# A change to a kernel

A Trainium2 kernel in Tile. Each change is traced through the code before it is run; then its result is given, and at the end why.

## The kernel

This version passes the check below.

~~~python
from contextlib import ExitStack
import concourse.bass as bass
import concourse.tile as tile
from concourse import mybir
from concourse.masks import make_identity, make_upper_triangular
from concourse._compat import with_exitstack
FP = mybir.dt.float32
I32 = mybir.dt.int32
AF = mybir.ActivationFunctionType
ALU = mybir.AluOpType
AX = mybir.AxisListType
@with_exitstack
def kernel_body(
    ctx: ExitStack,
    tc: tile.TileContext,
    x: bass.AP,
    w_qkva: bass.AP,
    gamma: bass.AP,
    router_w: bass.AP,
    w0: bass.AP,
    w1: bass.AP,
    wo: bass.AP,
    out: bass.AP,
):
    nc = tc.nc
    P = 128
    B, N, D = x.shape
    NE, _, H = w0.shape
    KC = D // P
    G, S = B, N
    CAP = (int(2.0 * S / NE) + 3) // 4 * 4
    NH = CAP // P
    U = 512
    UT = U // P
    UPG = S // U
    TPG = S // P
    NC_H = -(-H // P)
    HS = [min(P, H - c * P) for c in range(NC_H)]
    HF = H // P
    EPS = 1e-5
    GB = 2
    NB = G // GB
    T = GB * TPG
    UB = GB * UPG
    NS = -(-NC_H // 2)
    SW = [min(2 * P, H - s * 2 * P) for s in range(NS)]
    const = ctx.enter_context(tc.tile_pool(name="const", bufs=1))
    wpool = ctx.enter_context(tc.tile_pool(name="weights", bufs=8))
    pa = ctx.enter_context(tc.tile_pool(name="tokens", bufs=1))
    pg = ctx.enter_context(tc.tile_pool(name="gate", bufs=1))
    route = ctx.enter_context(tc.tile_pool(name="route", bufs=2))
    pb = ctx.enter_context(tc.tile_pool(name="experts", bufs=2))
    dram = ctx.enter_context(tc.tile_pool(name="dram", bufs=1, space=bass.MemoryType.DRAM))
    psum = ctx.enter_context(tc.tile_pool(name="psum", bufs=1, space=bass.MemoryType.PSUM))
    def ps_h(name):
        return psum.tile([P, 512], FP, tag="ps_h", name=name, bufs=4)
    def ps_y(name):
        return psum.tile([P, 512], FP, tag="ps_y", name=name, bufs=2)
    def ps_a(name):
        return psum.tile([P, 512], FP, tag="ps_a", name=name, bufs=2)
    gam = const.tile([P, KC], FP, tag="gam", name="gam")
    nc.scalar.dma_start(gam, gamma.rearrange("(c p) -> p c", p=P))
    wr = const.tile([P, KC, NE], FP, tag="wr", name="wr")
    nc.scalar.dma_start(wr, router_w.rearrange("(c p) e -> p c e", p=P))
    wq_sb = pa.tile([P, 3 * KC, D], FP, tag="wq_sb", name="wq_sb")
    nc.scalar.dma_start(wq_sb, w_qkva.rearrange("(c p) d -> p c d", p=P))
    def load_x(u):
        b, hf = divmod(u, UPG)
        t = pa.tile([P, UT, D], FP, tag="xt", name=f"xt{u}", bufs=4)
        nc.sync.dma_start(t, x[b, hf * U : (hf + 1) * U, :].rearrange("(i p) d -> p i d", p=P))
        return t
    def load_w(b, e, s):
        lo, w = s * 2 * P, SW[s]
        a = wpool.tile([P, 2, KC, 2 * P], FP, tag="w01", name=f"w01_{b}_{e}_{s}")
        nc.sync.dma_start(a[:, 0, :, :w], w0[e, :, lo : lo + w].rearrange("(k p) h -> p k h", p=P))
        nc.sync.dma_start(a[:, 1, :, :w], w1[e, :, lo : lo + w].rearrange("(k p) h -> p k h", p=P))
        return a
    def load_wo(b, e, s):
        lo, w = s * 2 * P, SW[s]
        o = wpool.tile([P, 2, D], FP, tag="wo", name=f"wo_{b}_{e}_{s}")
        if w == 2 * P:
            nc.sync.dma_start(o, wo[e, lo : lo + w, :].rearrange("(c p) d -> p c d", p=P))
        else:
            nc.sync.dma_start(o[:w, 0, :], wo[e, lo : lo + w, :])
        return o
    def load_expert(b, e):
        return [load_w(b, e, s) for s in range(NS)], [load_wo(b, e, s) for s in range(NS)]
    xts = {u: load_x(u) for u in range(3)}
    ident = const.tile([P, P], FP, tag="ident", name="ident")
    make_identity(nc, ident)
    before = const.tile([P, P], FP, tag="before", name="before")
    make_upper_triangular(nc, before, val=1.0, diag=False)
    ones = const.tile([P, P], FP, tag="ones", name="ones")
    nc.gpsimd.memset(ones, 1.0)
    slots = const.tile([P, CAP], FP, tag="slots", name="slots")
    nc.gpsimd.iota(slots, pattern=[[1, CAP]], base=0, channel_multiplier=0,
                   allow_small_or_imprecise_dtypes=True)
    desc = const.tile([P, NE], FP, tag="desc", name="desc")
    nc.gpsimd.iota(desc, pattern=[[-1, NE]], base=NE, channel_multiplier=0,
                   allow_small_or_imprecise_dtypes=True)
    rows = const.tile([P, TPG], FP, tag="rows", name="rows")
    nc.gpsimd.iota(rows, pattern=[[P, TPG]], base=0, channel_multiplier=1,
                   allow_small_or_imprecise_dtypes=True)
    powers = const.tile([P, 2, UT], FP, tag="powers", name="powers")
    nc.gpsimd.memset(powers[:, 0, :], -0.5)
    nc.gpsimd.memset(powers[:, 1, :], 0.5)
    wT = const.tile([P, KC, 3 * D], FP, tag="wT", name="wT")
    for k in range(KC):
        for half in range(2):
            pw = ps_h(f"pw_{k}_{half}")
            for c in range(3):
                nc.tensor.transpose(
                    pw[:, c * P : (c + 1) * P],
                    wq_sb[:, half * 3 + c, k * P : (k + 1) * P],
                    ident,
                )
            nc.vector.tensor_scalar(
                wT[:, k, half * 3 * P : (half + 1) * 3 * P], pw[:, : 3 * P],
                gam[:, k : k + 1], None, ALU.mult,
            )
    xn_d = [dram.tile([S, D], FP, tag=f"xn{g}", name=f"xn{g}") for g in range(G)]
    y_d = [dram.tile([NE * CAP, D], FP, tag=f"y{g}", name=f"y{g}") for g in range(G)]
    x1_d = [dram.tile([U, D], FP, tag=f"x1{u}", name=f"x1{u}") for u in range(G * UPG)]
    logits, gates, yrow, tok = {}, {}, {}, {}
    def moments(src, nm):
        st = pa.tile([P, UT, 6], FP, tag="bst", name=f"bst_{nm}", bufs=2)
        mv = pa.tile([P, UT, 2], FP, tag="bmv", name=f"bmv_{nm}", bufs=2)
        for i in range(UT):
            nc.vector.bn_stats(st[:, i, :], src[:, i, :])
            nc.vector.bn_aggr(mv[:, i, :], st[:, i, :])
        rs = pa.tile([P, UT], FP, tag="brs", name=f"brs_{nm}", bufs=2)
        nc.gpsimd.tensor_scalar(rs, mv[:, :, 1], EPS, None, ALU.add)
        nc.gpsimd.tensor_tensor(rs, rs, powers[:, 0, :], ALU.pow)
        return mv, rs
    def scale_rows(dst, src, mv, rs):
        for i in range(UT):
            nc.vector.tensor_scalar(
                dst[:, i, :], src[:, i, :], mv[:, i, 0:1], rs[:, i : i + 1],
                ALU.subtract, ALU.mult,
            )
    def to_channels(dst, src, nm, ps):
        for k in range(KC):
            pt = ps(f"pt_{nm}_{k}")
            for i in range(UT):
                nc.tensor.transpose(
                    pt[:, i * P : (i + 1) * P], src[:, i, k * P : (k + 1) * P], ident
                )
            nc.scalar.copy(dst[:, k, :], pt)
    carry = {}
    def unit_steps(u, ps_1, ps_2):
        b, hf = divmod(u, UPG)
        t = {}
        def norms():
            if u not in xts:
                xts[u] = load_x(u)
            xt = xts[u]
            mv, rs = moments(xt, f"a{u}")
            rn = pa.tile([P, UT], FP, tag="rn", name=f"rn_{u}", bufs=2)
            nc.gpsimd.tensor_tensor(rn, mv[:, :, 1], powers[:, 1, :], ALU.pow)
            nc.gpsimd.tensor_tensor(rn, rn, rs, ALU.mult)
            nc.gpsimd.tensor_scalar(rn, rn, float(D) ** 0.5, 1e-12, ALU.mult, ALU.max)
            nc.vector.reciprocal(rn, rn)
            nc.vector.scalar_tensor_tensor(rs, rs, float(D) ** 0.5, rn, ALU.mult, ALU.mult)
            h = pa.tile([P, UT, D], FP, tag="h", name=f"h_{u}", bufs=2)
            scale_rows(h, xt, mv, rs)
            t["h"] = h
        def h_channels():
            t["hT"] = pa.tile([P, KC, U], FP, tag="hT", name=f"hT_{u}", bufs=2)
            to_channels(t["hT"], t["h"], f"h{u}", ps_1)
            t["oT"] = pa.tile([P, KC, U], FP, tag="oT", name=f"oT_{u}")
        def project(c, nm):
            pp = ps_2(f"p{nm}_{u}_{c}")
            for k in range(KC):
                nc.tensor.matmul(
                    pp, lhsT=wT[:, k, c * P : (c + 1) * P], rhs=t["hT"][:, k, :],
                    start=(k == 0), stop=(k == KC - 1),
                )
            return pp
        def gate_a(c):
            ap = project(2 * KC + c, "a")
            t["at", c] = pa.tile([P, U], FP, tag="at", name=f"at_{u}_{c}", bufs=2)
            nc.scalar.activation(t["at", c], ap, AF.Sigmoid)
        def scan(c):
            kvp = project(KC + c, "kv")
            y = pa.tile([P, U], FP, tag=f"y{c}", name=f"y_{u}_{c}", bufs=2)
            first = 0.0 if hf == 0 else carry[c][:, U - 1 : U]
            nc.vector.tensor_tensor_scan(y, t["at", c], kvp, first, ALU.mult, ALU.add)
            carry[c] = y
        def mix(c):
            qp = project(c, "q")
            nc.vector.tensor_tensor(t["oT"][:, c, :], qp, carry[c], ALU.mult)
        def to_tokens(j):
            po = ps_1(f"po_{u}_{j}")
            for i in range(2):
                for c in range(KC):
                    nc.tensor.transpose(
                        po[:, i * D + c * P : i * D + (c + 1) * P],
                        t["oT"][:, c, (2 * j + i) * P : (2 * j + i + 1) * P],
                        ident,
                    )
            xs = xts[u][:, 2 * j : 2 * j + 2, :].rearrange("p i d -> p (i d)")
            nc.vector.tensor_tensor(xs, po, xs, ALU.add)
        def second_norm():
            xt = xts.pop(u)
            nc.sync.dma_start(x1_d[u].rearrange("(i p) d -> p i d", p=P), xt)
            mv, rs = moments(xt, f"f{u}")
            xn = pa.tile([P, UT, D], FP, tag="xn", name=f"xn_{u}", bufs=2)
            scale_rows(xn, xt, mv, rs)
            nc.sync.dma_start(
                xn_d[b][hf * U : (hf + 1) * U, :].rearrange("(i p) d -> p i d", p=P), xn
            )
            t["xn"] = xn
        def x_channels():
            t["xnT"] = pa.tile([P, KC, U], FP, tag="xnT", name=f"xnT_{u}")
            to_channels(t["xnT"], t["xn"], f"x{u}", ps_1)
        def router():
            blk, ub = divmod(u, UB)
            if ub == 0:
                logits[blk] = route.tile([P, T, NE], FP, tag="logits", name=f"logits{blk}", bufs=1)
            pl = ps_1(f"pl_{u}")
            for i in range(UT):
                for k in range(KC):
                    nc.tensor.matmul(
                        pl[:, i * NE : (i + 1) * NE],
                        lhsT=t["xnT"][:, k, i * P : (i + 1) * P], rhs=wr[:, k, :],
                        start=(k == 0), stop=(k == KC - 1),
                    )
            nc.scalar.copy(
                logits[blk][:, ub * UT : (ub + 1) * UT, :].rearrange("p i e -> p (i e)"),
                pl[:, : UT * NE],
            )
        first = [norms, h_channels]
        mixer = [f for c in range(KC) for f in (
            lambda c=c: gate_a(c), lambda c=c: scan(c), lambda c=c: mix(c))]
        mixer += [lambda: to_tokens(0), lambda: to_tokens(1)]
        return first, mixer, [second_norm, x_channels, router]
    def gate_steps(n):
        V = nc.vector
        tt = V.tensor_tensor
        v = {}
        def over_e(a):
            return a.unsqueeze(2).to_broadcast([P, T, NE])
        def ten(tag, shape):
            v[tag] = pg.tile(shape, FP, tag=tag, name=f"{tag}_{n}")
            return v[tag]
        def softmax():
            gates[n] = route.tile([P, 2, T], FP, tag="gates", name=f"gates{n}", bufs=2)
            yrow[n] = route.tile([P, 2, T], I32, tag="yrow", name=f"yrow{n}", bufs=2)
            tok[n] = route.tile([P, GB, NH, NE], I32, tag="tok", name=f"tok{n}", bufs=2)
            L = logits[n]
            raw = ten("raw", [P, T, NE])
            red = ten("red", [P, T])
            V.tensor_reduce(red, L, AX.X, ALU.max)
            tt(raw, L, over_e(red), ALU.subtract)
            nc.scalar.activation(raw, raw, AF.Exp)
            V.tensor_reduce(red, raw, AX.X, ALU.add)
            V.reciprocal(red, red)
            tt(raw, raw, over_e(red), ALU.mult)
        def top2():
            raw = v["raw"]
            gt = ten("gt", [P, 2, T])
            ms = ten("ms", [P, 2, T])
            m = ten("m", [P, 2, T, NE])
            sc = ten("sc", [P, T, NE])
            for r in range(2):
                V.tensor_reduce(gt[:, r, :], raw, AX.X, ALU.max)
                tt(sc, raw, over_e(gt[:, r, :]), ALU.is_equal)
                tt(sc, sc, desc.unsqueeze(1).to_broadcast([P, T, NE]), ALU.mult)
                V.tensor_reduce(ms[:, r, :], sc, AX.X, ALU.max)
                tt(m[:, r], sc, over_e(ms[:, r, :]), ALU.is_equal)
                if r == 0:
                    V.tensor_scalar(sc, m[:, 0], -1.0, 1.0, ALU.mult, ALU.add)
                    tt(raw, raw, sc, ALU.mult)
        def counts():
            m = v["m"]
            mg = m.rearrange("p r (g j) e -> p r g j e", g=GB)
            mc = ten("mc", [P, 2, GB, TPG + 1, NE])
            V.memset(mc[:, :, :, 0, :], 0.0)
            for j in range(TPG):
                tt(mc[:, :, :, j + 1, :], mc[:, :, :, j, :], mg[:, :, :, j, :], ALU.add)
            pos_ps = ps_a(f"pos_{n}")[:, : 2 * T * NE]
            v["pos_ps"] = pos_ps
            nc.tensor.matmul(pos_ps, lhsT=before, rhs=m.rearrange("p r t e -> p (r t e)"),
                             start=True, stop=False)
            nc.tensor.matmul(pos_ps, lhsT=ones, rhs=mc[:, :, :, :TPG, :], start=False, stop=True)
            cnt_ps = ps_a(f"cnt_{n}")
            nc.tensor.matmul(cnt_ps[:, : GB * NE], lhsT=ones, rhs=mc[:, 0, :, TPG, :],
                             start=True, stop=True)
            cnt = ten("cnt", [P, GB, NE])
            V.tensor_scalar(cnt.rearrange("p g e -> p (g e)"), cnt_ps[:, : GB * NE],
                            float(CAP), None, ALU.min)
        def places():
            m, cnt, gt, ms = v["m"], v["cnt"], v["gt"], v["ms"]
            pm = ten("pm", [P, 2, T, NE])
            pv = v["pos_ps"].rearrange("p (r t e) -> p r t e", r=2, e=NE)
            tt(pm[:, 0], pv[:, 0], m[:, 0], ALU.mult)
            tt(
                pm[:, 1].rearrange("p (g j) e -> p g j e", g=GB),
                pv[:, 1].rearrange("p (g j) e -> p g j e", g=GB),
                cnt.unsqueeze(2).to_broadcast([P, GB, TPG, NE]),
                ALU.add,
            )
            tt(pm[:, 1], pm[:, 1], m[:, 1], ALU.mult)
            pos = ten("pos", [P, 2, T])
            V.tensor_reduce(pos, pm, AX.X, ALU.add)
            keep = ten("keep", [P, 2, T])
            V.tensor_scalar(keep, pos, float(CAP), None, ALU.is_lt)
            tt(pos, pos, keep, ALU.mult)
            tt(gates[n], gt, keep, ALU.mult)
            V.tensor_scalar(ms, ms, float(-CAP), float(NE * CAP), ALU.mult, ALU.add)
            tt(yrow[n], ms, pos, ALU.add)
            for r in range(2):
                tt(
                    keep[:, r].rearrange("p (g j) -> p g j", g=GB),
                    keep[:, r].rearrange("p (g j) -> p g j", g=GB),
                    rows.unsqueeze(1).to_broadcast([P, GB, TPG]),
                    ALU.mult,
                )
                tt(pm[:, r], m[:, r], over_e(keep[:, r, :]), ALU.mult)
        def tokens(gl, part):
            pm, pos = v["pm"], v["pos"]
            if part == 0:
                v["ptok"] = ps_a(f"ptok_{n}_{gl}")
            ptok = v["ptok"]
            for q in range(part * 4, part * 4 + 4):
                r, j = divmod(q, TPG)
                t = gl * TPG + j
                at = pg.tile([P, CAP], FP, tag="oneh", name=f"oneh_{n}_{gl}_{q}", bufs=4)
                V.tensor_scalar(at, slots, pos[:, r, t : t + 1], None, ALU.is_equal)
                nc.tensor.matmul(
                    ptok[:NE, :CAP], lhsT=pm[:, r, t, :], rhs=at,
                    start=(q == 0), stop=(q == 2 * TPG - 1),
                )
            if part < 3:
                return
            te = pg.tile([NE, CAP], FP, tag="te", name=f"te_{n}_{gl}", bufs=2)
            nc.scalar.copy(te, ptok[:NE, :CAP])
            pk = ps_a(f"pk_{n}_{gl}")
            for hh in range(NH):
                nc.tensor.transpose(
                    pk[:, hh * NE : (hh + 1) * NE], te[:, hh * P : (hh + 1) * P], ident[:NE, :NE]
                )
            V.tensor_copy(tok[n][:, gl].rearrange("p h e -> p (h e)"), pk[:, : NH * NE])
        steps = [softmax, top2, counts, places]
        return steps + [lambda gl=gl, q=q: tokens(gl, q) for gl in range(GB) for q in range(4)]
    def combine_steps(n):
        steps = []
        xs = {}
        def tile_of(u, i):
            b, hf = divmod(u, UPG)
            if i == 0:
                xs[u] = pb.tile([P, UT, D], FP, tag="xc", name=f"xc{u}", bufs=2)
                nc.sync.dma_start(xs[u], x1_d[u].rearrange("(i p) d -> p i d", p=P))
            t = (u - n * UB) * UT + i
            for r in range(2):
                yg = pb.tile([P, D], FP, tag="yg", name=f"yg_{u}_{i}_{r}", bufs=6)
                nc.gpsimd.indirect_dma_start(
                    out=yg, out_offset=None, in_=y_d[b][:, :],
                    in_offset=bass.IndirectOffsetOnAxis(ap=yrow[n][:, r, t : t + 1], axis=0),
                )
                nc.vector.scalar_tensor_tensor(
                    xs[u][:, i, :], yg, gates[n][:, r, t : t + 1], xs[u][:, i, :],
                    ALU.mult, ALU.add,
                )
            if i == UT - 1:
                nc.sync.dma_start(
                    out[b, hf * U : (hf + 1) * U, :].rearrange("(i p) d -> p i d", p=P), xs[u]
                )
        for u in range(n * UB, (n + 1) * UB):
            steps += [lambda u=u, i=i: tile_of(u, i) for i in range(UT)]
        return steps
    def gather_unit(n, e):
        xs = []
        for q in range(GB * NH):
            gl, hh = divmod(q, NH)
            xg = pb.tile([P, D], FP, tag="xg", name=f"xg_{n}_{e}_{q}", bufs=8)
            nc.gpsimd.indirect_dma_start(
                out=xg, out_offset=None, in_=xn_d[n * GB + gl][:, :],
                in_offset=bass.IndirectOffsetOnAxis(ap=tok[n][:, gl, hh, e : e + 1], axis=0),
            )
            xs.append(xg)
        return xs
    def run_block(n, aside):
        calls, total = [0], len(aside)
        n_calls = NE * (NS + 2) - 8
        def pump():
            calls[0] += 1
            due = -(-total * calls[0] // n_calls)
            while aside and total - len(aside) < due:
                aside.pop(0)()
        for e in range(NE):
            ws, wos = weights.pop((n, e))
            xs = ahead.pop((n, e))
            xT = pb.tile([P, KC, U], FP, tag="xT", name=f"xT_{n}_{e}")
            for k in range(KC):
                pt = ps_y(f"px_{n}_{e}_{k}")
                for q in range(UT):
                    nc.tensor.transpose(
                        pt[:, q * P : (q + 1) * P], xs[q][:, k * P : (k + 1) * P], ident
                    )
                nc.vector.tensor_copy(xT[:, k, :], pt)
            if e + 1 < NE:
                ahead[n, e + 1] = gather_unit(n, e + 1)
                weights[n, e + 1] = load_expert(n, e + 1)
            elif n + 1 < NB:
                weights[n + 1, 0] = load_expert(n + 1, 0)
            hid = []
            for c in range(NC_H):
                hs, s, i = HS[c], c // 2, c % 2
                hp = []
                for r in range(2):
                    pp = ps_h(f"ph_{n}_{e}_{c}_{r}")
                    for k in range(KC):
                        nc.tensor.matmul(
                            pp[:hs, :], lhsT=ws[s][:, r, k, i * P : i * P + hs], rhs=xT[:, k, :],
                            start=(k == 0), stop=(k == KC - 1),
                        )
                    hp.append(pp)
                gl = pb.tile([P, U], FP, tag="gl", name=f"gl_{n}_{e}_{c}")
                nc.scalar.activation(gl[:hs, :], hp[0][:hs, :], AF.Gelu_apprx_tanh)
                ht = pb.tile([P, U], FP, tag="hid", name=f"hid_{n}_{e}_{c}", bufs=14)
                nc.vector.tensor_tensor(ht[:hs, :], hp[1][:hs, :], gl[:hs, :], ALU.mult)
                hid.append(ht)
                if c % 2 == 0:
                    pump()
            for gl in range(GB):
                g = n * GB + gl
                po = ps_y(f"py_{n}_{e}_{gl}")
                for hh in range(NH):
                    q = gl * NH + hh
                    for c in range(NC_H):
                        hs = HS[c]
                        nc.tensor.matmul(
                            po[:, hh * D : (hh + 1) * D],
                            lhsT=hid[c][:hs, q * P : (q + 1) * P], rhs=wos[c // 2][:hs, c % 2, :],
                            start=(c == 0), stop=(c == NC_H - 1),
                        )
                ot = pb.tile([P, NH, D], FP, tag="ot", name=f"ot_{n}_{e}_{gl}")
                nc.scalar.copy(ot.rearrange("p h d -> p (h d)"), po)
                nc.sync.dma_start(
                    y_d[g][e * CAP : (e + 1) * CAP, :].rearrange("(h p) d -> p h d", p=P), ot
                )
                pump()
        while aside:
            aside.pop(0)()
    def block_steps(n, ps_1, ps_2):
        parts = [unit_steps(u, ps_1, ps_2) for u in range(n * UB, (n + 1) * UB)]
        steps = list(parts[0][0])
        for i, (_, mixer, tail) in enumerate(parts):
            ahead_ = list(parts[i + 1][0]) if i + 1 < len(parts) else []
            steps += mixer[:3] + ahead_[:1] + mixer[3:] + ahead_[1:] + tail
        return steps + gate_steps(n)
    for f in block_steps(0, ps_y, ps_h):
        f()
    weights = {(0, 0): load_expert(0, 0)}
    ahead = {(0, 0): gather_unit(0, 0)}
    for n in range(NB):
        aside, late = [], []
        if n + 1 < NB:
            aside = block_steps(n + 1, ps_a, ps_a)
            aside.append(lambda n=n: ahead.update({(n + 1, 0): gather_unit(n + 1, 0)}))
        if n > 0:
            late = combine_steps(n - 1)
        order = [((i + 0.5) / len(a), i, f) for a in (aside, late) for i, f in enumerate(a)]
        run_block(n, [f for _, _, f in sorted(order, key=lambda x: x[0])])
    for f in combine_steps(NB - 1):
        f()
_INS = ['L0_attn_x', 'L0_attn_w_qkva', 'L0_attn_gamma', 'L0_ffn_router_w',
        'L0_ffn_w0_kernel', 'L0_ffn_w1_kernel', 'L0_ffn_wo_kernel']
_OUTS = [((8, 1024, 256), 'float32')]
def kernel(**inputs):
    import numpy as _np
    import concourse.bacc as _bacc
    import concourse.tile as _tile
    from concourse import mybir as _mybir
    from concourse.bass_utils import run_bass_kernel_spmd as _run
    nc = _bacc.Bacc("TRN2", target_bir_lowering=False, num_devices=1)
    arrays, args = {}, []
    for name in _INS:
        a = _np.ascontiguousarray(inputs[name])
        arrays[f"in_{name}_dram"] = a
        args.append(nc.dram_tensor(f"in_{name}_dram", a.shape, _mybir.dt.from_np(a.dtype), kind="ExternalInput").ap())
    for i, (shape, dtype) in enumerate(_OUTS):
        dt = _mybir.dt.from_np(_np.dtype(dtype))
        args.append(nc.dram_tensor(f"out_{i}_dram", shape, dt, kind="ExternalOutput").ap())
    with _tile.TileContext(nc) as tc:
        kernel_body(tc, *args)
    r = _run(nc, [arrays], core_ids=[0])
    got = tuple(r.results[0][f"out_{i}_dram"] for i in range(len(_OUTS)))
    return got[0]
~~~

## The check

Each version is built for the chip and then run in the instruction-level simulator with its race detector on. The run must end, and the outputs must be finite and agree with the reference within bounds. A version can fail by a data race, a semaphore race, a deadlock, NaN or inf, wrong values, a read of memory that it has not written, or a refusal by the build. The simulator fills memory that was never written with NaN and refuses most reads of bytes that still belong to an earlier tile. Tile gives a tile its slot at its first write; tiles of one tag take their slots in the order in which the code first writes them, while other ready work may be reordered; a deadlock over slots is found when the kernel is built.

## Change 1, to the kernel above

~~~diff
--- before.py
+++ after.py
@@ -52,12 +52,15 @@
     pb = ctx.enter_context(tc.tile_pool(name="experts", bufs=2))
     dram = ctx.enter_context(tc.tile_pool(name="dram", bufs=1, space=bass.MemoryType.DRAM))
     psum = ctx.enter_context(tc.tile_pool(name="psum", bufs=1, space=bass.MemoryType.PSUM))
-    def ps_h(name):
-        return psum.tile([P, 512], FP, tag="ps_h", name=name, bufs=4)
-    def ps_y(name):
-        return psum.tile([P, 512], FP, tag="ps_y", name=name, bufs=2)
+    BANKS = {"z": 2, "pa": 1, "pb": 1, "py": 2, "aside": 2}
+    def bank(tag, name):
+        return psum.tile([P, 512], FP, tag=tag, name=name, bufs=BANKS[tag])
     def ps_a(name):
-        return psum.tile([P, 512], FP, tag="ps_a", name=name, bufs=2)
+        return bank("aside", name)
+    turn = [0]
+    def ps_first(name):
+        turn[0] += 1
+        return bank(("z", "py", "pa", "z", "py", "pb")[turn[0] % 6], name)
     gam = const.tile([P, KC], FP, tag="gam", name="gam")
     nc.scalar.dma_start(gam, gamma.rearrange("(c p) -> p c", p=P))
     wr = const.tile([P, KC, NE], FP, tag="wr", name="wr")
@@ -66,7 +69,7 @@
     nc.scalar.dma_start(wq_sb, w_qkva.rearrange("(c p) d -> p c d", p=P))
     def load_x(u):
         b, hf = divmod(u, UPG)
-        t = pa.tile([P, UT, D], FP, tag="xt", name=f"xt{u}", bufs=4)
+        t = pa.tile([P, UT, D], FP, tag="xt", name=f"xt{u}", bufs=3)
         nc.sync.dma_start(t, x[b, hf * U : (hf + 1) * U, :].rearrange("(i p) d -> p i d", p=P))
         return t
     def load_w(b, e, s):
@@ -83,8 +86,6 @@
         else:
             nc.sync.dma_start(o[:w, 0, :], wo[e, lo : lo + w, :])
         return o
-    def load_expert(b, e):
-        return [load_w(b, e, s) for s in range(NS)], [load_wo(b, e, s) for s in range(NS)]
     xts = {u: load_x(u) for u in range(3)}
     ident = const.tile([P, P], FP, tag="ident", name="ident")
     make_identity(nc, ident)
@@ -107,7 +108,7 @@
     wT = const.tile([P, KC, 3 * D], FP, tag="wT", name="wT")
     for k in range(KC):
         for half in range(2):
-            pw = ps_h(f"pw_{k}_{half}")
+            pw = ps_first(f"pw_{k}_{half}")
             for c in range(3):
                 nc.tensor.transpose(
                     pw[:, c * P : (c + 1) * P],
@@ -138,38 +139,39 @@
                 dst[:, i, :], src[:, i, :], mv[:, i, 0:1], rs[:, i : i + 1],
                 ALU.subtract, ALU.mult,
             )
-    def to_channels(dst, src, nm, ps):
-        for k in range(KC):
-            pt = ps(f"pt_{nm}_{k}")
-            for i in range(UT):
-                nc.tensor.transpose(
-                    pt[:, i * P : (i + 1) * P], src[:, i, k * P : (k + 1) * P], ident
-                )
-            nc.scalar.copy(dst[:, k, :], pt)
+    def to_channels(dst, src, k, nm, ps):
+        pt = ps(f"pt_{nm}_{k}")
+        for i in range(UT):
+            nc.tensor.transpose(
+                pt[:, i * P : (i + 1) * P], src[:, i, k * P : (k + 1) * P], ident
+            )
+        nc.scalar.copy(dst[:, k, :], pt)
     carry = {}
-    def unit_steps(u, ps_1, ps_2):
+    def unit_steps(u, ps):
         b, hf = divmod(u, UPG)
         t = {}
-        def norms():
-            if u not in xts:
-                xts[u] = load_x(u)
-            xt = xts[u]
-            mv, rs = moments(xt, f"a{u}")
+        def first_moments():
+            for later in (u, u + 1):
+                if later < G * UPG and later not in xts:
+                    xts[later] = load_x(later)
+            t["mv"], t["rs"] = moments(xts[u], f"a{u}")
             rn = pa.tile([P, UT], FP, tag="rn", name=f"rn_{u}", bufs=2)
-            nc.gpsimd.tensor_tensor(rn, mv[:, :, 1], powers[:, 1, :], ALU.pow)
-            nc.gpsimd.tensor_tensor(rn, rn, rs, ALU.mult)
+            nc.gpsimd.tensor_tensor(rn, t["mv"][:, :, 1], powers[:, 1, :], ALU.pow)
+            nc.gpsimd.tensor_tensor(rn, rn, t["rs"], ALU.mult)
             nc.gpsimd.tensor_scalar(rn, rn, float(D) ** 0.5, 1e-12, ALU.mult, ALU.max)
+            t["rn"] = rn
+        def first_norm():
+            rn, rs = t["rn"], t["rs"]
             nc.vector.reciprocal(rn, rn)
             nc.vector.scalar_tensor_tensor(rs, rs, float(D) ** 0.5, rn, ALU.mult, ALU.mult)
-            h = pa.tile([P, UT, D], FP, tag="h", name=f"h_{u}", bufs=2)
-            scale_rows(h, xt, mv, rs)
-            t["h"] = h
-        def h_channels():
-            t["hT"] = pa.tile([P, KC, U], FP, tag="hT", name=f"hT_{u}", bufs=2)
-            to_channels(t["hT"], t["h"], f"h{u}", ps_1)
-            t["oT"] = pa.tile([P, KC, U], FP, tag="oT", name=f"oT_{u}")
+            t["h"] = pa.tile([P, UT, D], FP, tag="h", name=f"h_{u}")
+            scale_rows(t["h"], xts[u], t["mv"], rs)
+        def h_channels(k):
+            if k == 0:
+                t["hT"] = pa.tile([P, KC, U], FP, tag="hT", name=f"hT_{u}", bufs=2)
+            to_channels(t["hT"], t["h"], k, f"h{u}", ps)
         def project(c, nm):
-            pp = ps_2(f"p{nm}_{u}_{c}")
+            pp = ps(f"p{nm}_{u}_{c}")
             for k in range(KC):
                 nc.tensor.matmul(
                     pp, lhsT=wT[:, k, c * P : (c + 1) * P], rhs=t["hT"][:, k, :],
@@ -178,8 +180,10 @@
             return pp
         def gate_a(c):
             ap = project(2 * KC + c, "a")
-            t["at", c] = pa.tile([P, U], FP, tag="at", name=f"at_{u}_{c}", bufs=2)
-            nc.scalar.activation(t["at", c], ap, AF.Sigmoid)
+            at = pa.tile([P, U], FP, tag="at", name=f"at_{u}_{c}", bufs=2)
+            nc.scalar.activation(at, ap, AF.Tanh, scale=0.5)
+            nc.gpsimd.tensor_scalar(at, at, 0.5, 0.5, ALU.mult, ALU.add)
+            t["at", c] = at
         def scan(c):
             kvp = project(KC + c, "kv")
             y = pa.tile([P, U], FP, tag=f"y{c}", name=f"y_{u}_{c}", bufs=2)
@@ -187,10 +191,12 @@
             nc.vector.tensor_tensor_scan(y, t["at", c], kvp, first, ALU.mult, ALU.add)
             carry[c] = y
         def mix(c):
+            if c == 0:
+                t["oT"] = pa.tile([P, KC, U], FP, tag="oT", name=f"oT_{u}")
             qp = project(c, "q")
             nc.vector.tensor_tensor(t["oT"][:, c, :], qp, carry[c], ALU.mult)
         def to_tokens(j):
-            po = ps_1(f"po_{u}_{j}")
+            po = ps(f"po_{u}_{j}")
             for i in range(2):
                 for c in range(KC):
                     nc.tensor.transpose(
@@ -200,24 +206,25 @@
                     )
             xs = xts[u][:, 2 * j : 2 * j + 2, :].rearrange("p i d -> p (i d)")
             nc.vector.tensor_tensor(xs, po, xs, ALU.add)
+        def second_moments():
+            nc.sync.dma_start(x1_d[u].rearrange("(i p) d -> p i d", p=P), xts[u])
+            t["mv"], t["rs"] = moments(xts[u], f"f{u}")
         def second_norm():
-            xt = xts.pop(u)
-            nc.sync.dma_start(x1_d[u].rearrange("(i p) d -> p i d", p=P), xt)
-            mv, rs = moments(xt, f"f{u}")
             xn = pa.tile([P, UT, D], FP, tag="xn", name=f"xn_{u}", bufs=2)
-            scale_rows(xn, xt, mv, rs)
+            scale_rows(xn, xts.pop(u), t["mv"], t["rs"])
             nc.sync.dma_start(
                 xn_d[b][hf * U : (hf + 1) * U, :].rearrange("(i p) d -> p i d", p=P), xn
             )
             t["xn"] = xn
-        def x_channels():
-            t["xnT"] = pa.tile([P, KC, U], FP, tag="xnT", name=f"xnT_{u}")
-            to_channels(t["xnT"], t["xn"], f"x{u}", ps_1)
+        def x_channels(k):
+            if k == 0:
+                t["xnT"] = pa.tile([P, KC, U], FP, tag="xnT", name=f"xnT_{u}")
+            to_channels(t["xnT"], t["xn"], k, f"x{u}", ps)
         def router():
             blk, ub = divmod(u, UB)
             if ub == 0:
                 logits[blk] = route.tile([P, T, NE], FP, tag="logits", name=f"logits{blk}", bufs=1)
-            pl = ps_1(f"pl_{u}")
+            pl = ps(f"pl_{u}")
             for i in range(UT):
                 for k in range(KC):
                     nc.tensor.matmul(
@@ -229,11 +236,13 @@
                 logits[blk][:, ub * UT : (ub + 1) * UT, :].rearrange("p i e -> p (i e)"),
                 pl[:, : UT * NE],
             )
-        first = [norms, h_channels]
+        def each(f):
+            return [lambda c=c: f(c) for c in range(KC)]
+        first = [first_moments, first_norm] + each(h_channels)
         mixer = [f for c in range(KC) for f in (
             lambda c=c: gate_a(c), lambda c=c: scan(c), lambda c=c: mix(c))]
-        mixer += [lambda: to_tokens(0), lambda: to_tokens(1)]
-        return first, mixer, [second_norm, x_channels, router]
+        mixer += each(to_tokens)
+        return first, mixer, [second_moments, second_norm] + each(x_channels) + [router]
     def gate_steps(n):
         V = nc.vector
         tt = V.tensor_tensor
@@ -244,8 +253,8 @@
             v[tag] = pg.tile(shape, FP, tag=tag, name=f"{tag}_{n}")
             return v[tag]
         def softmax():
-            gates[n] = route.tile([P, 2, T], FP, tag="gates", name=f"gates{n}", bufs=2)
-            yrow[n] = route.tile([P, 2, T], I32, tag="yrow", name=f"yrow{n}", bufs=2)
+            gates[n] = route.tile([P, 2, T], FP, tag="gates", name=f"gates{n}", bufs=3)
+            yrow[n] = route.tile([P, 2, T], I32, tag="yrow", name=f"yrow{n}", bufs=3)
             tok[n] = route.tile([P, GB, NH, NE], I32, tag="tok", name=f"tok{n}", bufs=2)
             L = logits[n]
             raw = ten("raw", [P, T, NE])
@@ -344,31 +353,39 @@
         steps = [softmax, top2, counts, places]
         return steps + [lambda gl=gl, q=q: tokens(gl, q) for gl in range(GB) for q in range(4)]
     def combine_steps(n):
-        steps = []
-        xs = {}
-        def tile_of(u, i):
+        xs, rows_of = {}, {}
+        def fetch(u, i):
             b, hf = divmod(u, UPG)
             if i == 0:
                 xs[u] = pb.tile([P, UT, D], FP, tag="xc", name=f"xc{u}", bufs=2)
                 nc.sync.dma_start(xs[u], x1_d[u].rearrange("(i p) d -> p i d", p=P))
             t = (u - n * UB) * UT + i
+            rows_of[u, i] = []
             for r in range(2):
                 yg = pb.tile([P, D], FP, tag="yg", name=f"yg_{u}_{i}_{r}", bufs=6)
                 nc.gpsimd.indirect_dma_start(
                     out=yg, out_offset=None, in_=y_d[b][:, :],
                     in_offset=bass.IndirectOffsetOnAxis(ap=yrow[n][:, r, t : t + 1], axis=0),
                 )
+                rows_of[u, i].append(yg)
+        def add(u, i):
+            b, hf = divmod(u, UPG)
+            t = (u - n * UB) * UT + i
+            for r, yg in enumerate(rows_of.pop((u, i))):
                 nc.vector.scalar_tensor_tensor(
                     xs[u][:, i, :], yg, gates[n][:, r, t : t + 1], xs[u][:, i, :],
                     ALU.mult, ALU.add,
                 )
             if i == UT - 1:
                 nc.sync.dma_start(
-                    out[b, hf * U : (hf + 1) * U, :].rearrange("(i p) d -> p i d", p=P), xs[u]
-                )
-        for u in range(n * UB, (n + 1) * UB):
-            steps += [lambda u=u, i=i: tile_of(u, i) for i in range(UT)]
-        return steps
+                    out[b, hf * U : (hf + 1) * U, :].rearrange("(i p) d -> p i d", p=P),
+                    xs.pop(u),
+                )
+        return [(lambda u=u, i=i: fetch(u, i), lambda u=u, i=i: add(u, i))
+                for u in range(n * UB, (n + 1) * UB) for i in range(UT)]
+    units = [(n, e) for n in range(NB) for e in range(NE)]
+    sets = [(n, e, s) for n, e in units for s in range(NS)]
+    w01, wos, sums, inputs, cols = {}, {}, {}, {}, {}
     def gather_unit(n, e):
         xs = []
         for q in range(GB * NH):
@@ -379,92 +396,201 @@
                 in_offset=bass.IndirectOffsetOnAxis(ap=tok[n][:, gl, hh, e : e + 1], axis=0),
             )
             xs.append(xg)
-        return xs
-    def run_block(n, aside):
-        calls, total = [0], len(aside)
-        n_calls = NE * (NS + 2) - 8
-        def pump():
-            calls[0] += 1
-            due = -(-total * calls[0] // n_calls)
-            while aside and total - len(aside) < due:
-                aside.pop(0)()
-        for e in range(NE):
-            ws, wos = weights.pop((n, e))
-            xs = ahead.pop((n, e))
-            xT = pb.tile([P, KC, U], FP, tag="xT", name=f"xT_{n}_{e}")
-            for k in range(KC):
-                pt = ps_y(f"px_{n}_{e}_{k}")
-                for q in range(UT):
-                    nc.tensor.transpose(
-                        pt[:, q * P : (q + 1) * P], xs[q][:, k * P : (k + 1) * P], ident
-                    )
-                nc.vector.tensor_copy(xT[:, k, :], pt)
-            if e + 1 < NE:
-                ahead[n, e + 1] = gather_unit(n, e + 1)
-                weights[n, e + 1] = load_expert(n, e + 1)
-            elif n + 1 < NB:
-                weights[n + 1, 0] = load_expert(n + 1, 0)
-            hid = []
-            for c in range(NC_H):
-                hs, s, i = HS[c], c // 2, c % 2
-                hp = []
-                for r in range(2):
-                    pp = ps_h(f"ph_{n}_{e}_{c}_{r}")
-                    for k in range(KC):
-                        nc.tensor.matmul(
-                            pp[:hs, :], lhsT=ws[s][:, r, k, i * P : i * P + hs], rhs=xT[:, k, :],
-                            start=(k == 0), stop=(k == KC - 1),
-                        )
-                    hp.append(pp)
-                gl = pb.tile([P, U], FP, tag="gl", name=f"gl_{n}_{e}_{c}")
-                nc.scalar.activation(gl[:hs, :], hp[0][:hs, :], AF.Gelu_apprx_tanh)
-                ht = pb.tile([P, U], FP, tag="hid", name=f"hid_{n}_{e}_{c}", bufs=14)
-                nc.vector.tensor_tensor(ht[:hs, :], hp[1][:hs, :], gl[:hs, :], ALU.mult)
-                hid.append(ht)
-                if c % 2 == 0:
-                    pump()
-            for gl in range(GB):
-                g = n * GB + gl
-                po = ps_y(f"py_{n}_{e}_{gl}")
-                for hh in range(NH):
-                    q = gl * NH + hh
-                    for c in range(NC_H):
-                        hs = HS[c]
-                        nc.tensor.matmul(
-                            po[:, hh * D : (hh + 1) * D],
-                            lhsT=hid[c][:hs, q * P : (q + 1) * P], rhs=wos[c // 2][:hs, c % 2, :],
-                            start=(c == 0), stop=(c == NC_H - 1),
-                        )
-                ot = pb.tile([P, NH, D], FP, tag="ot", name=f"ot_{n}_{e}_{gl}")
-                nc.scalar.copy(ot.rearrange("p h d -> p (h d)"), po)
-                nc.sync.dma_start(
-                    y_d[g][e * CAP : (e + 1) * CAP, :].rearrange("(h p) d -> p h d", p=P), ot
-                )
-                pump()
-        while aside:
-            aside.pop(0)()
-    def block_steps(n, ps_1, ps_2):
-        parts = [unit_steps(u, ps_1, ps_2) for u in range(n * UB, (n + 1) * UB)]
+        inputs[n, e] = xs
+    def input_channels(n, e, k):
+        if k == 0:
+            cols[n, e] = pb.tile([P, KC, GB, CAP], FP, tag="xT", name=f"xT_{n}_{e}")
+        pt = ps_a(f"px_{n}_{e}_{k}")
+        for q in range(UT):
+            nc.tensor.transpose(
+                pt[:, q * P : (q + 1) * P], inputs[n, e][q][:, k * P : (k + 1) * P], ident
+            )
+        nc.vector.tensor_copy(cols[n, e][:, k, :, :].rearrange("p g s -> p (g s)"), pt)
+    def column_sums(n, e):
+        xT = cols[n, e]
+        b11, b12, b21, b22 = xT[:, 0, 0], xT[:, 0, 1], xT[:, 1, 0], xT[:, 1, 1]
+        tb = pb.tile([P, 4, CAP], FP, tag="tb", name=f"tb_{n}_{e}")
+        t1, t2, t3, t4 = (tb[:, i, :] for i in range(4))
+        V = nc.vector
+        V.tensor_tensor(t1, b12, b11, ALU.subtract)
+        V.tensor_tensor(t2, b22, t1, ALU.subtract)
+        V.tensor_tensor(t3, b22, b12, ALU.subtract)
+        V.tensor_tensor(t4, b21, t2, ALU.subtract)
+        cols[n, e] = b11, b21, b22, t1, t2, t3, t4
+    def row_sums(j):
+        n, e, s = sets[j]
+        w = SW[s]
+        (a11, a12), (a21, a22) = [[w01[j][:, r, k, :w] for k in range(KC)] for r in range(2)]
+        sb = pb.tile([P, 4, 2 * P], FP, tag="sb", name=f"sb_{n}_{e}_{s}")
+        s1, s2, s3, s4 = (sb[:, i, :w] for i in range(4))
+        nc.gpsimd.tensor_tensor(s1, a21, a22, ALU.add)
+        nc.gpsimd.tensor_tensor(s2, s1, a11, ALU.subtract)
+        nc.gpsimd.tensor_tensor(s3, a11, a21, ALU.subtract)
+        nc.gpsimd.tensor_tensor(s4, a12, s2, ALU.subtract)
+        sums[j] = a11, a12, a22, s1, s2, s3, s4
+    class Set:
+        def __init__(self, j):
+            self.j = j
+            self.n, self.e, self.s = sets[j]
+            self.nq = min(2, NC_H - 2 * self.s)
+            self.hs = HS[2 * self.s]
+            self.wide = slice(0, self.nq * CAP)
+            self.a = sums.pop(j)
+            self.b = cols[self.n, self.e]
+        def mm(self, ps, a, b, first):
+            hs = self.hs
+            for i in range(self.nq):
+                nc.tensor.matmul(
+                    ps[:hs, i * CAP : (i + 1) * CAP], lhsT=a[:, i * hs : (i + 1) * hs], rhs=b,
+                    start=first and i == 0, stop=True, skip_group_check=True,
+                )
+        def ten(self, tag, nm, bufs):
+            t = pb.tile([P, 2 * CAP], FP, tag=tag, name=f"{nm}_{self.n}_{self.e}_{self.s}", bufs=bufs)
+            return t[: self.hs, self.wide]
+        def cut(self, ps):
+            return ps[: self.hs, self.wide]
+    ys = {}
+    def outputs(st, part):
+        gl, hh = divmod(part, 2)
+        n, e, s, hs = st.n, st.e, st.s, st.hs
+        if part % 2 == 0 and s == 0:
+            ys[n, e, gl] = bank("py", f"py_{n}_{e}_{gl}")
+        po = ys[n, e, gl]
+        for i in range(st.nq):
+            nc.tensor.matmul(
+                po[:, hh * D : (hh + 1) * D],
+                lhsT=st.hid[:hs, gl, i, hh * P : (hh + 1) * P], rhs=wos[st.j][:hs, i, :],
+                start=(s == 0 and hh == 0 and i == 0), stop=True, skip_group_check=True,
+            )
+        if part % 2 == 1 and s == NS - 1:
+            g = n * GB + gl
+            ot = pb.tile([P, NH, D], FP, tag="ot", name=f"ot_{n}_{e}_{gl}")
+            nc.scalar.copy(ot.rearrange("p h d -> p (h d)"), ys.pop((n, e, gl)))
+            nc.sync.dma_start(
+                y_d[g][e * CAP : (e + 1) * CAP, :].rearrange("(h p) d -> p h d", p=P), ot
+            )
+    def first_gate(st):
+        V = nc.vector
+        cg = st.ten("cg", "c12", 4)
+        V.tensor_tensor(cg, st.snap1, st.cut(st.pb), ALU.add)
+        nc.scalar.activation(cg, cg, AF.Gelu_apprx_tanh)
+        return cg
+    def second_gate(st, cg):
+        V = nc.vector
+        h22 = st.h2[: st.hs, 1, st.wide]
+        V.tensor_tensor(h22, h22, cg, ALU.mult)
+    def run_set(j, last, pump):
+        V, A = nc.vector, nc.scalar
+        st = Set(j)
+        a11, a12, a22, s1, s2, s3, s4 = st.a
+        b11, b21, b22, t1, t2, t3, t4 = st.b
+        nm = f"{st.n}_{st.e}_{st.s}"
+        z, p_a = bank("z", f"z_{nm}"), bank("pa", f"pa_{nm}")
+        st.hid = pb.tile([P, GB, 2, CAP], FP, tag="hid", name=f"hid_{nm}", bufs=3)
+        st.h2 = st.hid.rearrange("p g c s -> p g (c s)")
+        zz = st.cut(z)
+        st.mm(z, a11, b11, True)
+        snap0 = st.ten("snap", "sn0", 5)
+        A.copy(snap0, zz)
+        if last:
+            cg = first_gate(last)
+        st.mm(p_a, a12, b21, True)
+        c11 = st.ten("cg", "c11", 4)
+        V.tensor_tensor(c11, snap0, st.cut(p_a), ALU.add)
+        if last:
+            second_gate(last, cg)
+        A.activation(c11, c11, AF.Gelu_apprx_tanh)
+        if last:
+            outputs(last, 0)
+        st.mm(z, s2, t2, False)
+        st.snap1 = st.ten("snap", "sn1", 5)
+        A.copy(st.snap1, zz)
+        p_b = st.pb = bank("pb", f"pb_{nm}")
+        st.mm(p_b, s1, t1, True)
+        if last:
+            outputs(last, 1)
+        st.mm(z, s3, t3, False)
+        snap2 = st.ten("snap", "sn2", 5)
+        A.copy(snap2, zz)
+        V.tensor_tensor(st.h2[: st.hs, 1, st.wide], snap2, st.cut(p_b), ALU.add)
+        pump()
+        if last:
+            outputs(last, 2)
+            outputs(last, 3)
+        st.mm(z, a22, t4, False)
+        V.tensor_tensor(st.h2[: st.hs, 0, st.wide], zz, c11, ALU.mult)
+        st.mm(p_b, s4, b22, False)
+        pump()
+        return st
+    def block_steps(n, ps):
+        parts = [unit_steps(u, ps) for u in range(n * UB, (n + 1) * UB)]
         steps = list(parts[0][0])
         for i, (_, mixer, tail) in enumerate(parts):
-            ahead_ = list(parts[i + 1][0]) if i + 1 < len(parts) else []
-            steps += mixer[:3] + ahead_[:1] + mixer[3:] + ahead_[1:] + tail
+            nxt = list(parts[i + 1][0]) if i + 1 < len(parts) else []
+            steps += mixer[:3] + nxt[:2] + mixer[3:] + nxt[2:] + tail
         return steps + gate_steps(n)
-    for f in block_steps(0, ps_y, ps_h):
+    AHEAD = 6
+    def load_set(j):
+        if j < len(sets):
+            w01[j] = load_w(*sets[j])
+    def load_out(j):
+        if j < len(sets):
+            wos[j] = load_wo(*sets[j])
+    for f in block_steps(0, ps_first):
         f()
-    weights = {(0, 0): load_expert(0, 0)}
-    ahead = {(0, 0): gather_unit(0, 0)}
-    for n in range(NB):
-        aside, late = [], []
-        if n + 1 < NB:
-            aside = block_steps(n + 1, ps_a, ps_a)
-            aside.append(lambda n=n: ahead.update({(n + 1, 0): gather_unit(n + 1, 0)}))
-        if n > 0:
-            late = combine_steps(n - 1)
-        order = [((i + 0.5) / len(a), i, f) for a in (aside, late) for i, f in enumerate(a)]
-        run_block(n, [f for _, _, f in sorted(order, key=lambda x: x[0])])
-    for f in combine_steps(NB - 1):
-        f()
+    for j in range(AHEAD):
+        load_set(j)
+        load_out(j)
+    gather_unit(0, 0)
+    for k in range(KC):
+        input_channels(0, 0, k)
+    column_sums(0, 0)
+    row_sums(0)
+    PUMPS = 2 * NE * NS
+    with tc.manual_schedule():
+        last = None
+        for n in range(NB):
+            plan = {}
+            if n + 1 < NB:
+                steps = block_steps(n + 1, ps_a)
+                for i, f in enumerate(steps):
+                    plan.setdefault(i * (PUMPS - 8) // len(steps), []).append(f)
+                plan.setdefault(PUMPS - 7, []).append(lambda n=n: gather_unit(n + 1, 0))
+            if n > 0:
+                for i, (fetch, add) in enumerate(combine_steps(n - 1)):
+                    plan.setdefault(6 + 5 * i, []).append(fetch)
+                    plan.setdefault(8 + 5 * i, []).append(add)
+            at = [0]
+            def pump():
+                for f in plan.pop(at[0], []):
+                    f()
+                j, half = at[0] // 2 + n * NE * NS, at[0] % 2
+                e, s = at[0] // (2 * NS), j % NS
+                nxt = (n, e + 1) if e + 1 < NE else (n + 1, 0)
+                if nxt in units:
+                    if half == 0 and s == 0 and e + 1 < NE:
+                        gather_unit(*nxt)
+                    if half == 1 and s == 3:
+                        input_channels(*nxt, 0)
+                    if half == 0 and s == 4:
+                        input_channels(*nxt, 1)
+                    if half == 1 and s == 4:
+                        column_sums(*nxt)
+                at[0] += 1
+            for j in range(n * NE * NS, (n + 1) * NE * NS):
+                if j + 1 < len(sets):
+                    row_sums(j + 1)
+                st = run_set(j, last, pump)
+                load_set(j + AHEAD)
+                load_out(j + AHEAD)
+                last = st
+        cg = first_gate(last)
+        second_gate(last, cg)
+        for part in range(4):
+            outputs(last, part)
+    for fetch, add in combine_steps(NB - 1):
+        fetch()
+        add()
 _INS = ['L0_attn_x', 'L0_attn_w_qkva', 'L0_attn_gamma', 'L0_ffn_router_w',
         'L0_ffn_w0_kernel', 'L0_ffn_w1_kernel', 'L0_ffn_wo_kernel']
 _OUTS = [((8, 1024, 256), 'float32')]
~~~

### Trace

1. The hunks, in order.
- PSUM: `BANKS = {"z": 2, "pa": 1, "pb": 1, "py": 2, "aside": 2}` replaces ps_h/ps_y/ps_a. `ps_first` rotates over z, py, pa, pb.
- `xt` goes from 4 to 3 slots and `h` from 2 to 1.
- Unit steps are split into smaller closures. Sigmoid becomes Tanh plus a Pool affine.
- `gates` and `yrow` go to 3 slots.
- Combine is split into fetch and add.
- The expert body becomes seven products (`row_sums`, `column_sums`, `run_set`) with new tags tb, sb, snap, cg and a reshaped hid.
- The driver runs under `tc.manual_schedule()` with a `plan` of pumps.

2. Shapes. x is [8,1024,256], so KC=2, TPG=8, UPG=2, G=8, NB=4, T=16, UB=4. `pt` fills U=512=GB*CAP, so CAP=256, NE=8, NH=2. H is not printed. The `o[:w, 0, :]` branch fits an odd NC_H. The pumps use s==3 and s==4, so NS is at least 5. With `bufs=14` for the old hid, H near 1368 fits: NC_H=11, NS=6, last width 88. The number matters in step 9.

3. Is the algebra right? Take A11,A12 = w0 halves, A21,A22 = w1 halves, and b(k,g). z gets a11·b11 (P1), then s2·t2, then s3·t3, then a22·(b21−t2). Expanded, the last value is A21·B11+A22·B21, which is w1 on group 0. C11 = P1 + a12·b21. p_b holds s1·t1, so snap2+p_b is C22. Then s4·b22 is added, and snap1+p_b is C12, w0 on group 1. `second_gate` multiplies C22 by gelu(C12), and `h2[:,0]` is C21 times gelu(C11). The values agree with the old hidden product.

4. Accumulation flags. `start=first and i == 0`: for nq=2 the i=1 matmul has no start. The Trainium skill's PSUM page says the first flag clears the bits of the whole 2 KiB bank over the written quadrants, so columns 256–511 have clear bits and are overwritten. Later `first=False` products add. With hs=88, quadrants 0–2 are cleared and all products use the same rows. In `outputs`, start is only at s==0, hh==0, i==0; hh=1 then overwrites clear columns, and s=1..5 add. ScalarE copies of z between products leave the bits alone.

5. Do accesses to z and p_b get ordered? `A.copy(snap0, zz)` precedes the next z matmul in code, and Tile tracks that write-after-read, by bank. `V.tensor_tensor(st.h2[...1...], snap2, st.cut(p_b))` precedes `st.mm(p_b, s4, b22, False)`. `first_gate(last)` reads the old pb before `bank("pb")` is first written in the next set, so the single slot is freed in code order. Each Vector op has just one PSUM input (snap0, snap1, snap2, c11 are SBUF).

6. PSUM slots under fixed order. Could a tile's first write wait on a later access?
- z and pa live within one set.
- py: two live tiles per expert; the s=5 outputs of expert e are issued in set 0 of e+1, and the s=0 outputs of e+1 in set 1. Copies come first.
- aside: `pos_ps` is held from counts to places and `ptok` over four steps, while `input_channels` may slip in a px tile. That makes two live at most; cnt is finished inside counts, and pk comes after te has read ptok. Slots are taken from a free pool, so the second bank serves px repeatedly.

Total 2+1+1+2+2 = 8 banks.

7. SBUF slots by lifetime.
- xt: at first_moments of u+1, tiles u, u+1, u+2 are live, and u−1 was popped by second_norm. Three suffice, including unit 4 at the block boundary.
- h_u is read by h_channels before mixer u, so one slot suffices for h_{u+1}.
- w01: j+1..j+6 live after run_set(j), 6 of 8; wo: j..j+6, 7 of 8.
- sb: row_sums(j+1) precedes run_set(j): sets j and j+1, 2 of 2; sb j−1 had its last read in run_set(j−1).
- tb and xT: expert e and e+1, 2 of 2.
- hid: j−1 and j, of 3. snap: sn1 of the last set plus up to three, 4 of 5. cg: at most 2 of 4.
- xg: 4 per unit, of 8. gates/yrow: n−1 (combine), n, n+1, 3 of 3. tok: n, n+1.

No cycle appears.

8. SBUF bytes per partition, 32-byte rounding. const: 32+64+1536+1024+96+6144=8896. weights: 32768+16384=49152. tokens: 6144+12288+384+4096+8192+4096+4096+8192+8192+4096=59776. gate: 4864+4096+2048=11008. route: 512+384+384+256=1536. experts: xc 8192, yg 6144, xg 8192, xT 8192, tb 8192, sb 8192, snap 10240, cg 8192, hid 12288, ot 4096 = 81920. The sum is 212288. The SBUF page leaves about 208 KiB, 212992. It fits with 704 bytes; the margin is thin, and the page's figure is approximate.

9. Pumps. run_set calls pump twice, so at[0] runs 0..95 for NS=6. Steps: 17 per unit ×4 + 12 = 80, placed at i*88//80, the last at 86. gather_unit(n+1,0) is at 89, and input_channels for the next block at 84+7=91 and 92, column_sums at 93: gathered before use. Middle: e=3, gather e+1 at pump 36, channels at 43 and 44, sums at 45; Set for e+1 is built after pump 47. Combine: fetch 6+5·15=81, add 83, both under 96. With NS=5 (PUMPS=80) these would be lost, but that H is unprinted and the old constants fit NS=6. Fetch at 6 falls in set 3, after block n−1's last y_d writes in set 0.

10. Last set: nq=1, hs=88, `a[:, 0:88]`, `wos[...][:88,0,:]`, `hid[:88, gl, 0, ...]`: every byte read is written, since `wide` is 0:256, which is c=0. w01 reads stop at `:w`.

11. Gate change: 0.5·tanh(x/2)+0.5 equals sigmoid. The Pool op works in place on an SBUF tile, never PSUM. row_sums on Pool also uses SBUF only. `first_norm` reads rn and rs kept in t; brs/bmv have at most two live, since u+1's first norm is finished before second_moments of u.

12. Names: load_expert and tile_of have no users left; wos, sums, cols are filled before Set reads them (row_sums(0), column_sums(0,0) before the loop). `last` carries over blocks, and the final gate and outputs run after the loop. manual_schedule's own rules are not printed.

13. Weighing: no fault was followed to a failure. The riskiest new access is the mid-accumulation reuse of z and the one pb bank over sets, closed by `cg = first_gate(last)` standing before `p_b = st.pb = bank("pb", ...)`. Remaining doubt is the 704-byte margin and the unseen H. A pass is forecast.

Verdict before the run: it passes the check (chance of passing: 83 in 100).

### Result

The version passed the check. It also gave the right result on a Trainium2 chip.

## Why change 1 passed

A near version deadlocked:

~~~text
DeadlockException: Deadlock detected!
Tile gates2_7036 (needed by I-7200, InstTensorTensor from kernel.py::318) is waiting for a slot of tag 'gates' of pool 'route' (bufs=2); all of that tag's slots are held by gates0_661, gates1_3518.
Tile sb_1_7_0_7337 (needed by I-7338, InstTensorTensor from kernel.py::426) is waiting for a slot of tag 'sb' of pool 'experts' (bufs=2); all of that tag's slots are held by sb_1_6_4_7154, sb_1_6_5_7243.
If the tiles on a line above must be live at the same time, raise bufs= for their tag or give some of them another tag.
  line 612, in kernel: with _tile.TileContext(nc) as tc:
~~~

From that version to this one:

~~~diff
--- before.py
+++ after.py
@@ -254,6 +254,6 @@
             return v[tag]
         def softmax():
-            gates[n] = route.tile([P, 2, T], FP, tag="gates", name=f"gates{n}", bufs=2)
-            yrow[n] = route.tile([P, 2, T], I32, tag="yrow", name=f"yrow{n}", bufs=2)
+            gates[n] = route.tile([P, 2, T], FP, tag="gates", name=f"gates{n}", bufs=3)
+            yrow[n] = route.tile([P, 2, T], I32, tag="yrow", name=f"yrow{n}", bufs=3)
             tok[n] = route.tile([P, GB, NH, NE], I32, tag="tok", name=f"tok{n}", bufs=2)
             L = logits[n]
~~~

The place closest to breaking is the `gates`/`yrow` tag. While block 1's experts run, the pumps plan `block_steps(2, ps_a)` beside `combine_steps(0)`. There are 17·4 + 12 = 80 steps, so `places` is step 71 and lands at pump 71·88//80 = 78. It holds the first write, `tt(gates[n], gt, keep, ALU.mult)`. The adds reading `gates[0]` sit at 8+5i; those for i=14 and 15 come at pumps 78 (after `places` in that list) and 83. `gates[1]` is read only in the next block. Three tiles are therefore live at once, and `bufs=3` on both lines holds them.

The near version had 2. Its message names `gates2` waiting while `gates0` and `gates1` hold both slots. Under `manual_schedule` the adds freeing `gates0` likely stand behind that write on Vector. `yrow` is first written in `places` too, and its last fetch is at pump 81, but the fetches are issued on Pool, not on Vector. The `sb` line is likely a knock-on, since `row_sums` runs ahead while the sets stop.

The old kernel also had 2 slots and wrote `gates2` before the last combine steps, but without `manual_schedule`, so ready combine work could likely move ahead; that kernel passed, but the reordering itself is inferred. The deciding rule, a slot at first write, comes from the check; the pump numbers come from the code.

The trace in hindsight. The forecast was right. Step 7 decided it with "gates/yrow: n−1 (combine), n, n+1, 3 of 3", which is the count the near version lacked, though it placed no write against a pump. Step 7 is false in "sn1 of the last set plus up to three, 4 of 5": `first_gate(last)` reads the old `snap1` before the new one is written, and `snap0` is spent by then, so at most 2 are live. Step 13 named the reuse of `z` and the `pb` bank rather than `gates` as the riskiest access. Step 2 guessed NS=6; `sb_1_6_5` followed by `sb_1_7_0` in the message supports it. The byte total, 212288, recounts correctly and the pass settles that it fits. Step 12 left manual_schedule's rules open.

To carry over. When a kernel moves to a fixed issue order with work from neighbouring blocks interleaved, place each tag's first write and the last read of its oldest tile on the pump count; if the write comes first and the read stands behind it on the same engine in that fixed order, let `bufs` cover every block alive there, give some of the tiles another tag, or put the read first in the plan.
